# A change to a kernel

A Trainium2 kernel in raw Bass. Each change is traced through the code before it is run; then its result is given, and at the end why.

## The inputs

From the reference program:

~~~python
kernel_name = 'mk_perceiver_d1_seqx_r8_0c5f5b'
~~~

The reference program's inputs, by name, type and shape:

~~~text
x: float32 [4, 32, 256]
ctx_512: float32 [4, 512, 64]
L0_xattn_Wq: float32 [256, 256]
L0_xattn_Wkv_expand: float32 [512, 64]
L0_xattn_Wout: float32 [256, 256]
L0_attn_Wq: float32 [256, 256]
L0_attn_bq: float32 [256]
L0_attn_Bq: float32 [16, 256]
L0_attn_Aq: float32 [256, 16]
L0_attn_Wk: float32 [256, 256]
L0_attn_bk: float32 [256]
L0_attn_Bk: float32 [16, 256]
L0_attn_Ak: float32 [256, 16]
L0_attn_Wv: float32 [256, 256]
L0_attn_bv: float32 [256]
L0_attn_Bv: float32 [16, 256]
L0_attn_Av: float32 [256, 16]
L0_attn_Wo: float32 [256, 256]
L0_attn_bo: float32 [256]
L0_attn_Bo: float32 [16, 256]
L0_attn_Ao: float32 [256, 16]
L0_ffn_router_w: float32 [32, 256]
L0_ffn_expert_bias: float32 [32]
L0_ffn_gate_w: float32 [32, 128, 256]
L0_ffn_up_w: float32 [32, 128, 256]
L0_ffn_down_w: float32 [32, 256, 128]
L0_ffn_shared_gate_w: float32 [128, 256]
L0_ffn_shared_up_w: float32 [128, 256]
L0_ffn_shared_down_w: float32 [256, 128]
~~~

## The kernel

This version passes the check below. Parts that the changes do not touch are left out, as marked.

~~~python
from contextlib import ExitStack
import concourse.bass as bass
from concourse import mybir
F32 = mybir.dt.float32
BF16 = mybir.dt.bfloat16
F32R = mybir.dt.float32r
ALU = mybir.AluOpType
ACT = mybir.ActivationFunctionType
AX_X = mybir.AxisListType.X
B, S, D, L = 4, 32, 256, 64
T = B * S
DC = D // 128
NH, HD = 16, 16
G = 4
NG = NH // G
V1 = HD + 1
R = 16
LORA_SCALE = 8.0 / R
SM_SCALE = HD ** -0.5
E, I, K = 32, 128, 4
CLIP = 7.0
WARM = 6
EPS = 1e-5
PAIRS = E // 2
GU = 4 * I
PAIR = DC * GU + 2 * D
SLOTS = 8
RAW = 8
WHOLE = 4
HI_LO = ((0, 0), (0, 1), (1, 0))
SENTINEL = 3e38
TINY = 1e-30
IDENT, HMASK = 0, 128
CONSTS = HMASK + G
XWO, NEGIDENT = 0, DC * D
BIASQ = NEGIDENT + 128
BIASK, BIASV, BIASO, EBIAS = BIASQ + 2, BIASQ + 4, BIASQ + 6, BIASQ + 8
ROUTER = EBIAS + E
SMALL = ROUTER + DC * E
ONES, BO = 0, T
def raw_slot(p):
    return p if p < RAW else (p - WHOLE) % RAW
def build(nc, x, consts, mask, small, ctx_kv, x_wq, lora, rows, attn_w, shared_w, moe_w, out):
    with ExitStack() as ctx:
        def sb(name, shape, dt=F32):
            return ctx.enter_context(nc.sbuf_tensor(name, shape, dt))
        def pb(name):
            return ctx.enter_context(nc.psum_tensor(name, [128, 512], F32))
        def pb2(name):
            return ctx.enter_context(nc.psum_tensor(name, [128, 2, 512], F32))
        def sem(name):
            return ctx.enter_context(nc.semaphore(name))
        consts_sb = sb("consts_sb", [128, CONSTS])
        x_sb = sb("x_sb", [T, D])
        mask_sb = sb("mask_sb", [T, 128 + G * S], BF16)
        small_sb = sb("small_sb", [128, SMALL])
        ctx_sb = sb("ctx_sb", [2 * L, T + D])
        xwq_sb = sb("xwq_sb", [128, DC, D])
        lora_sb = sb("lora_sb", [128, 2 * D])
        rows_sb = sb("rows_sb", [1, T + D])
        aw_sb = sb("aw_sb", [128, 4, DC * D])
        shared_sb = sb("shared_sb", [128, DC * 2 * I + D])
        gu_raw = sb("gu_raw", [128, RAW, DC * GU])
        gu_w = sb("gu_w", [128, SLOTS, 2, DC * GU], F32R)
        dn_w = sb("dn_w", [128, PAIRS * 2 * D])
        ident = consts_sb[:, IDENT:IDENT + 128]
        hmask = consts_sb[:, HMASK:HMASK + G]
        xwo = small_sb[:, XWO:XWO + DC * D].rearrange("p (c n) -> p c n", c=DC)
        negident = small_sb[:, NEGIDENT:NEGIDENT + 128]
        minus_mean = sb("minus_mean", [128, 128])
        stats = sb("stats", [T, 3, 6])
        moments = sb("moments", [T, 3, 2])
        var_eps = sb("var_eps", [T, 3])
        rstd = sb("rstd", [T, 3])
        clip_at = sb("clip_at", [T, 2])
        inv_sqrt_power = sb("inv_sqrt_power", [T, 1])
        ln_floor = sb("ln_floor", [T, 1])
        xc = sb("xc", [T, D])
        xcT = sb("xcT", [128, DC, T])
        xcT2 = sb("xcT2", [128, DC, T])
        xnT = sb("xnT", [128, DC, T])
        xfT = sb("xfT", [128, DC, T])
        lora_v = sb("lora_v", [128, DC, D])
        bo_centred = sb("bo_centred", [128, DC])
        wo_sum = sb("wo_sum", [128, DC])
        wo_mean = sb("wo_mean", [128, DC])
        woc = sb("woc", [128, DC, D])
        qT = sb("qT", [128, 2, DC, T])
        k_heads = sb("k_heads", [128, DC, G, T])
# ... lines 90 to 109 left out
        inv_root = sb("inv_root", [T, E])
        score2 = sb("score2", [T, E + 1])
        key = sb("key", [T, E + K])
        top8 = sb("top8", [T, 8])
        replaced = sb("replaced", [T, E + K])
        weight = sb("weight", [T, E + 1])
        weight_sum = sb("weight_sum", [T, 2])
        gate = sb("gate", [T, E])
        gu_clip = sb("gu_clip", [T, 4, 2, 2, I])
        h = sb("h", [T, 2, 2, I])
        hT = sb("hT", [128, 2, 2, T])
        xnT_parts = sb("xnT_parts", [128, 2, DC, T], F32R)
        y_sb = sb("y_sb", [T, D])
        bE, bXT0, bXT1, bY = (pb(n) for n in ("bE", "bXT0", "bXT1", "bY"))
        bP = (pb2("bP0"), pb2("bP1"))
        bXT = (bXT0, bXT1)
        bLora = (bXT0, bXT1, bY, bE)
        bBO = bP[1][:, 1, 0:DC]
        bRB = bP[0][:, 0]
        bLogits, bShared = bXT1, bXT0
        bHT = (bXT1, bXT0)
        bGU = (bP[0][:, 0], bP[0][:, 1], bP[1][:, 0], bP[1][:, 1], bE)
        ld = {n: sem("ld_" + n) for n in ("x", "consts", "mask", "small", "ctx", "xwq", "lora", "rows", "aw_kq", "aw_vo", "shared")}
        ld_gu = [sem(f"ld_gu{p}") for p in range(PAIRS)]
        ld_dn = [sem(f"ld_dn{p}") for p in range(PAIRS)]
        zeroed = sem("zeroed")
        powers_set = sem("powers_set")
# ... lines 137 to 140 left out
        xc_ready = sem("xc_ready")
        ln_step = sem("ln_step")
        mean_ready = sem("mean_ready")
        var_ready = sem("var_ready")
        rstd_ready = [sem(f"rstd_ready{n}") for n in range(3)]
        rb_psum = sem("rb_psum")
        xt_psum = sem("xt_psum")
        xt0_ready = sem("xt0_ready")
        xt1_ready = sem("xt1_ready")
        xn_ready = sem("xn_ready")
# ... lines 151 to 164 left out
        clip_at_set = sem("clip_at_set")
# ... lines 166 to 192 left out
        root_ready = sem("root_ready")
        route_step = sem("route_step")
        gate_ready = sem("gate_ready")
        gu_ready = sem("gu_ready")
        clip_ready = sem("clip_ready")
        silu_ready = sem("silu_ready")
        h_ready = sem("h_ready")
        hT_psum = sem("hT_psum")
        hT_ready = sem("hT_ready")
        gu_hi_ready = sem("gu_hi_ready")
        gu_lo_ready = [sem(f"gu_lo_ready{c}") for c in range(DC)]
        y_done = sem("y_done")
        fin = sem("fin")
        stored = sem("stored")
        block = ctx.enter_context(nc.Block())
        @block.sync
        def _(sp):
            for name, dst, src in (("x", x_sb[:], x), ("xwq", xwq_sb[:], x_wq), ("mask", mask_sb[:], mask), ("lora", lora_sb[:], lora),
                                   ("aw_kq", aw_sb[:, 0:2], attn_w[:, 0:2]), ("small", small_sb[:], small),
                                   ("aw_vo", aw_sb[:, 2:4], attn_w[:, 2:4]), ("rows", rows_sb[:], rows)):
                sp.dma_start(dst, src).then_inc(ld[name], 16)
            def load_gu(p):
                if p >= RAW + WHOLE:
                    sp.wait_ge(gu_ready, p - RAW - WHOLE + 2)
                elif p >= RAW:
                    for c in range(DC):
                        sp.wait_ge(gu_lo_ready[c], p - RAW + 1)
                sp.dma_start(gu_raw[:, raw_slot(p)], moe_w[:, p * PAIR:p * PAIR + DC * GU]).then_inc(ld_gu[p], 16)
            def load_dn(p):
                sp.dma_start(dn_w[:, p * 2 * D:(p + 1) * 2 * D], moe_w[:, p * PAIR + DC * GU:(p + 1) * PAIR]
                             ).then_inc(ld_dn[p], 16)
            load_gu(WHOLE)
            load_gu(WHOLE + 1)
            load_gu(WHOLE + 2)
            load_gu(0)
            sp.dma_start(shared_sb[:], shared_w).then_inc(ld["shared"], 16)
            for p in range(1, WHOLE):
                load_gu(p)
            load_gu(WHOLE + 3)
            for p in range(WHOLE):
                load_dn(p)
            for p in range(RAW, PAIRS):
                load_gu(p)
                load_dn(p - RAW + WHOLE)
            for p in range(PAIRS - RAW + WHOLE, PAIRS):
                load_dn(p)
            sp.wait_ge(fin, 1)
            sp.dma_start(out, y_sb[:]).then_inc(stored, 16)
            sp.wait_ge(stored, 16)
        @block.gpsimd
        def _(pool):
            nc.gpsimd.memset(warm_sb[:], 1.0).then_inc(warm_set, 1)
            nc.gpsimd.memset(minus_mean[:], -1.0 / D).then_inc(powers_set, 1)
            nc.gpsimd.memset(inv_sqrt_power[:], -0.5).then_inc(powers_set, 1)
            nc.gpsimd.memset(ln_floor[:], 2.0 ** -64).then_inc(powers_set, 1)
            nc.gpsimd.memset(v_heads[:], 0.0).then_inc(zeroed, 1)
            nc.gpsimd.memset(key[:, E:E + K], SENTINEL).then_inc(zeroed, 1)
            nc.gpsimd.memset(score2[:, E:E + 1], 2e-20).then_inc(zeroed, 1)
            pool.wait_ge(zeroed, 3)
            for j in range(G):
                nc.gpsimd.memset(v_heads[j * S:(j + 1) * S, :, :, j, HD], 1.0).then_inc(zeroed, 1)
            pool.wait_ge(zeroed, 3 + G)
            pool.wait_ge(powers_set, 3)
            def inverse_sqrt(n):
                pool.wait_ge(var_ready, n + 1)
                nc.gpsimd.tensor_tensor(rstd[:, n:n + 1], var_eps[:, n:n + 1], inv_sqrt_power[:], ALU.pow
                                        ).then_inc(rstd_ready[n], 1)
            inverse_sqrt(0)
            pool.wait_ge(ld["aw_vo"], 16)
            for c in range(DC):
                cols = slice(c * D, (c + 1) * D)
                pool.wait_ge(lora_v_ready, c + 1)
                nc.gpsimd.tensor_tensor(aw_sb[:, 2, cols], aw_sb[:, 2, cols], lora_v[:, c], ALU.add
                                        ).then_inc(v_merged, 1)
            inverse_sqrt(1)
            pool.wait_ge(shift_ready, 2 * DC)
            def gu_low(p, c):
                pool.wait_ge(gu_hi_ready, p - WHOLE + 1)
                cols = slice(c * GU, (c + 1) * GU)
                nc.gpsimd.tensor_tensor(gu_w[:, p % SLOTS, 1, cols], gu_raw[:, raw_slot(p), cols],
                                        gu_w[:, p % SLOTS, 0, cols], ALU.subtract).then_inc(gu_lo_ready[c], 1)
            for p in range(WHOLE, PAIRS):
                for c in range(DC):
                    if (p, c) == (WHOLE + 2, 0):
                        inverse_sqrt(2)
                        pool.wait_ge(gate_ready, 1)
                    gu_low(p, c)
        @block.tensor
        def _(pe):
            aw = [aw_sb[:, m].rearrange("p (c n) -> p c n", c=DC) for m in range(4)]
            def merge_lora(m, c):
                r = slice(32 * m, 32 * m + R)
                nc.tensor.matmul(bLora[m][:, c * D:(c + 1) * D], lora_sb[r, c * 128:(c + 1) * 128], lora_sb[r, D:],
                                 start=True, stop=True).then_inc(lora_psum[m], 1)
            def project_T(which, c, w, x_t, done):
                for k in range(DC):
                    last = nc.tensor.matmul(bP[c][:, which, 0:T], w[:, k, c * 128:(c + 1) * 128], x_t[:, k, :],
                                            start=(k == 0), stop=(k == DC - 1))
                last.then_inc(done, 1)
            def values(bank, x_t, w, chunks, batches):
                for b in batches:
                    for k in range(chunks):
                        for j in range(G):
                            last = nc.tensor.matmul(
                                bank[j * S:(j + 1) * S, b * NG * HD:(b + 1) * NG * HD],
                                x_t(k)[:, b * S:(b + 1) * S],
                                w(k).rearrange("p (n j d) -> p n j d", j=G, d=HD)[:, :, j, :],
                                start=(k == 0), stop=(k == chunks - 1), skip_group_check=True)
                return last
            def scores(a, c):
                for g in range(2):
                    r = slice(64 * g, 64 * g + 64)
                    if a == 0:
                        nc.tensor.matmul(bP[c][:, g, 0:128], mask_sb[:, 0:128], mask_sb[:, 128:],
                                         start=True, stop=False, skip_group_check=True)
                for b in range(B):
                    for g in range(2):
                        r = slice(64 * g, 64 * g + 64)
                        nc.tensor.matmul(bP[c][b * S:(b + 1) * S, g, 0:G * S], qT[r, a, c, b * S:(b + 1) * S],
                                         k_heads[r, c, :, b * S:(b + 1) * S],
                                         start=(a == 1), stop=True, skip_group_check=True).then_inc(scores_ready, 1)
            def transpose_probs(a, c):
                pe.wait_ge(exp_ready, 2 * a + c + 1)
                for g in range(2):
                    last = nc.tensor.transpose(bP[c][:, 0, g * T:(g + 1) * T],
                                               probs[:, c, g * G * S:(g + 1) * G * S], ident)
                last.then_inc(probsT_psum, 1)
            def attend(a, c):
                for g in range(2):
                    for b in range(B):
                        last = nc.tensor.matmul(bP[c][b * S:(b + 1) * S, 1, g * G * V1:(g + 1) * G * V1],
                                                probsT[:, c, g, b * S:(b + 1) * S], v_heads[:, b, 2 * c + g],
                                                start=True, stop=True, skip_group_check=True)
                last.then_inc(pv_ready, 1)
            def transpose_heads(a, c):
                pe.wait_ge(heads_ready, 2 * a + c + 1)
                nc.tensor.transpose(bP[c][:, 0, 0:T], heads_out[:, a, c * 128:(c + 1) * 128], ident
                                    ).then_inc(headsT_psum, 1)
            def add_to_y(a, k, w):
                return nc.tensor.matmul(bY[:, 0:D], heads_outT[:, a, k, :], w[:, k, :],
                                        start=False, stop=(k == DC - 1), skip_group_check=True)
            def add_to_xt(a, k, w, c):
                return nc.tensor.matmul(bXT[c][:, 0:T], w[:, k, c * 128:(c + 1) * 128], heads_outT[:, a, k, :],
                                        start=False, stop=(k == DC - 1), skip_group_check=True)
# ... lines 337 to 341 left out
            for c in range(DC):
                nc.tensor.matmul(bP[c][:, 0, 0:T], ctx_sb[0:L, T + c * 128:T + (c + 1) * 128],
                                 ctx_sb[0:L, 0:T], start=True, stop=True).then_inc(k_psum, 1)
            pe.wait_ge(ld["consts"], 16)
            pe.wait_ge(xc_ready, 1)
            for c in range(DC):
                nc.tensor.transpose(bP[c][:, 1, 0:T], xc[:, c * 128:(c + 1) * 128], ident).then_inc(xc_psum, 1)
            values(bY, lambda k: ctx_sb[L:2 * L, 0:T], lambda k: ctx_sb[L:2 * L, T:T + D], 1, range(B)
                   ).then_inc(v_psum, 1)
# ... lines 351 to 381 left out
            def add_x_to_xt(c):
                nc.tensor.matmul(bXT[c][:, 0:T], x_sb[:, c * 128:(c + 1) * 128], ident, start=True, stop=False,
                                 skip_group_check=True)
# ... lines 385 to 393 left out
            for c in range(DC):
                nc.tensor.matmul(bXT[c][:, 0:T], moments[:, 1, 0:1].to_broadcast([T, 128]), negident,
                                 start=False, stop=True, skip_group_check=True).then_inc(xt_psum, 1)
            pe.wait_ge(rstd_ready[1], 1)
            nc.tensor.matmul(bRB[:, 0:T], rstd[:, 1:2].to_broadcast([T, 128]), ident, start=True, stop=True
                             ).then_inc(rb_psum, 1)
            nc.tensor.matmul(bBO, ident, small_sb[:, BIASO:BIASO + DC], start=True, stop=False)
            for k in range(DC):
                last = nc.tensor.matmul(bBO, minus_mean[:],
                                        small_sb[:, BIASO + k:BIASO + k + 1].to_broadcast([128, DC]),
                                        start=False, stop=(k == DC - 1))
            last.then_inc(bo_psum, 1)
            def values_part(batches):
                return values(bE, lambda k: xnT[:, k, :], lambda k: aw[2][:, k, :], DC, batches)
# ... lines 408 to 445 left out
            def gate_up_whole(n, k):
                return nc.tensor.matmul(bGU[n % 5][:, 0:GU], xfT[:, k, :], gu_raw[:, raw_slot(n - 1), k * GU:(k + 1) * GU],
                                        start=(k == 0), stop=(k == DC - 1))
            def gate_up(n):
                if n > 5:
                    pe.wait_ge(h_ready, n - 4)
                for k in range(DC):
                    if n <= WHOLE:
                        pe.wait_ge(ld_gu[n - 1], 16)
                        last = gate_up_whole(n, k)
                    else:
                        pe.wait_ge(gu_lo_ready[k], n - WHOLE)
                        for a, w in HI_LO:
                            last = nc.tensor.matmul(bGU[n % 5][:, 0:GU], xnT_parts[:, a, k, :],
                                                    gu_w[:, (n - 1) % SLOTS, w, k * GU:(k + 1) * GU],
                                                    start=(k == 0 and a == w == 0), stop=(k == DC - 1 and a == 1))
                last.then_inc(gu_ready, 1)
            def transpose_h(n, width=2):
                pe.wait_ge(h_ready, n + 1)
                for e in range(width):
                    last = nc.tensor.transpose(bHT[n % 2][:, e * T:(e + 1) * T], h[:, n % 2, e, :], ident)
                last.then_inc(hT_psum, 1)
            def down(n):
                pe.wait_ge(ld_dn[n - 1], 16)
                pe.wait_ge(hT_ready, n + 1)
                for e in range(2):
                    at = (n - 1) * 2 * D + e * D
                    last = nc.tensor.matmul(bY[:, 0:D], hT[:, n % 2, e, :], dn_w[:, at:at + D],
                                            start=False, stop=(n == PAIRS and e == 1), skip_group_check=True)
                last.then_inc(y_done, 1)
            pe.wait_ge(ld_gu[0], 16)
            pe.wait_ge(xf0_ready, 1)
            gate_up_whole(1, 0)
            pe.wait_ge(xf1_ready, 1)
            for k in range(DC):
                last = nc.tensor.matmul(bLogits[:, 0:E], xfT[:, k, :], small_sb[:, ROUTER + k * E:ROUTER + (k + 1) * E],
                                        start=(k == 0), stop=(k == DC - 1))
            last.then_inc(logits_ready, 1)
            gate_up_whole(1, 1).then_inc(gu_ready, 1)
            pe.wait_ge(ld["shared"], 16)
            for k in range(DC):
                last = nc.tensor.matmul(bShared[:, 0:2 * I], xfT[:, k, :], shared_sb[:, k * 2 * I:(k + 1) * 2 * I],
                                        start=(k == 0), stop=(k == DC - 1))
            last.then_inc(gu_ready, 1)
            for n in range(2, WHOLE + 1):
                gate_up(n)
            pe.wait_ge(xt_lo_ready, 1)
            gate_up(WHOLE + 1)
            transpose_h(0, width=1)
            transpose_h(1)
            pe.wait_ge(hT_ready, 1)
            pe.wait_ge(ln_step, 3)
            nc.tensor.matmul(bY[:, 0:D], hT[:, 0, 0, :], shared_sb[:, DC * 2 * I:], start=False, stop=False,
                             skip_group_check=True).then_inc(y_done, 1)
            for n in range(2, PAIRS + 1):
                if n + 4 <= PAIRS:
                    gate_up(n + 4)
                transpose_h(n)
                down(n - 1)
            down(PAIRS)
        @block.scalar
        def _(act):
            act.dma_start(ctx_sb[:], ctx_kv).then_inc(ld["ctx"], 16)
            act.dma_start(consts_sb[:], consts).then_inc(ld["consts"], 16)
            nc.scalar.preload_act_table_set("natural_log_exp_and_others")
            def exp_half(a, c):
                act.wait_ge(shift_ready, 2 * a + c + 1)
                if (a, c) == (0, 0):
                    act.wait_ge(rstd_ready[0], 1)
                nc.scalar.activation(probs[:, c], shifted[:, c], ACT.Exp, scale=(SM_SCALE if a else rstd[:, 0:1])
                                     ).then_inc(exp_ready, 1)
            def copy_v(j, src):
                r = slice(j * S, (j + 1) * S)
                return nc.scalar.activation(v_heads[r, :, :, j, 0:HD],
                                            src[r, 0:D].rearrange("p (b n d) -> p b n d", n=NG, d=HD), ACT.Copy)
            def copy_probsT(a):
                act.wait_ge(probsT_psum, 2 * a + 2)
                nc.scalar.activation(probsT[:, 1], bP[1][:, 0, 0:DC * T], ACT.Copy).then_inc(probsT_act_ready, 1)
            def copy_lora_v(c):
                act.wait_ge(lora_psum[2], DC)
                nc.scalar.activation(lora_v[:, c], bY[:, c * D:(c + 1) * D], ACT.Copy, scale=LORA_SCALE
                                     ).then_inc(lora_v_ready, 1)
            def gu_high(p):
                act.wait_ge(ld_gu[p], 16)
                if p - WHOLE >= SLOTS:
                    act.wait_ge(gu_ready, p - SLOTS + 2)
                nc.scalar.activation(gu_w[:, p % SLOTS, 0], gu_raw[:, raw_slot(p)], ACT.Copy).then_inc(gu_hi_ready, 1)
            for c, done in ((0, xc0_ready), (1, xc1_ready)):
                act.wait_ge(xc_psum, c + 1)
                nc.scalar.activation(xcT[:, c], bP[c][:, 1, 0:T], ACT.Copy).then_inc(done, 1)
            act.wait_ge(zeroed, 3 + G)
            act.wait_ge(v_psum, 1)
            copy_v(0, bY)
            for c in range(DC):
                act.wait_ge(q_psum, c + 1)
                nc.scalar.activation(qT[:, 0, c], bP[c][:, 1, 0:T], ACT.Copy).then_inc(q_ready, 1)
            copy_v(1, bY).then_inc(v_act_ready, 1)
            exp_half(0, 0)
            exp_half(0, 1)
            copy_lora_v(0)
            copy_probsT(0)
            copy_lora_v(1)
            for c in range(DC):
                act.wait_ge(headsT_psum, c + 1)
                nc.scalar.activation(heads_outT[:, 0, c], bP[c][:, 0, 0:T], ACT.Copy).then_inc(headsT_ready, 1)
            gu_high(WHOLE)
            act.wait_ge(xt_psum, 1)
            nc.scalar.activation(xcT2[:, 0], bXT0[:, 0:T], ACT.Copy).then_inc(xt0_ready, 1)
            act.wait_ge(bo_psum, 1)
            nc.scalar.activation(bo_centred[:], bBO, ACT.Copy).then_inc(bo_ready, 1)
            act.wait_ge(lora_merged, 5)
            nc.scalar.activation(wo_mean[:], wo_sum[:], ACT.Copy, scale=-1.0 / D).then_inc(wo_mean_ready, 1)
            act.wait_ge(wo_mean_ready, 1)
            for k in range(DC):
                nc.scalar.activation(woc[:, k], aw_sb[:, 3, k * D:(k + 1) * D], ACT.Identity, bias=wo_mean[:, k:k + 1]
                                     ).then_inc(woc_ready, 1)
            for c in range(DC):
# ... lines 563 to 579 left out
            act.wait_ge(xf0_ready, 1)
            nc.scalar.activation(xnT_parts[:, 0], xfT[:], ACT.Copy).then_inc(xt_hi_ready, 1)
            act.wait_ge(rstd_ready[2], 1)
            act.wait_ge(logits_ready, 1)
# ... lines 584 to 596 left out
            nc.scalar.preload_act_table(ACT.Silu)
            def silu_unit(n):
                act.wait_ge(clip_ready, n + 1)
                width = 2 if n else 1
                bank = bGU[n % 5] if n else bShared
                dst = bank[:, 0:width * 2 * I].rearrange("p (e w i) -> p e w i", e=width, w=2)[:, :, 0, :]
                nc.scalar.activation(dst, gu_clip[:, n % 4, 0:width, 0, :], ACT.Silu, scale=rstd[:, 2:3]
                                     ).then_inc(silu_ready, 1)
            def hT_unit(n, width=2):
                act.wait_ge(hT_psum, n + 1)
                nc.scalar.activation(hT[:, n % 2, 0:width], bHT[n % 2][:, 0:width * T], ACT.Copy
                                     ).then_inc(hT_ready, 1)
            gu_high(WHOLE + 2)
            silu_unit(0)
            silu_unit(1)
            gu_high(WHOLE + 3)
            hT_unit(0, width=1)
            for n in range(1, PAIRS):
                silu_unit(n + 1)
                if n + 3 + WHOLE < PAIRS:
                    gu_high(n + 3 + WHOLE)
                hT_unit(n)
            hT_unit(PAIRS)
        @block.vector
        def _(dve):
            links = {"route": 0}
            def link(ins, which, s):
                links[which] += 1
                ins.then_inc(s, 1)
                dve.wait_ge(s, links[which])
            def mean_and_variance(n):
                dve.wait_ge(ln_step, n + 1)
                nc.vector.bn_aggr(moments[:, n], stats[:, n]).then_inc(mean_ready, 1)
                dve.wait_ge(mean_ready, n + 1)
                scale = 1.0 if n else SM_SCALE ** -2
                nc.vector.tensor_scalar(var_eps[:, n:n + 1], moments[:, n, 1:2], scale, EPS * scale, ALU.mult, ALU.add
                                        ).then_inc(var_ready, 1)
            def spread_keys(a, c):
                dve.wait_ge(k_psum, DC * a + c + 1)
                src = bP[c][:, 0, 0:T].unsqueeze(1).to_broadcast([128, G, T])
                mask = hmask.unsqueeze(2).to_broadcast([128, G, T])
                if a == 0:
                    ins = nc.vector.tensor_tensor(k_heads[:, c], src, mask, ALU.mult)
                else:
                    ins = nc.vector.scalar_tensor_tensor(k_heads[:, c], src, small_sb[:, BIASK + c:BIASK + c + 1],
                                                         mask, ALU.add, ALU.mult)
                ins.then_inc(k_ready, 1)
            def shift_half(a, c):
                dve.wait_ge(scores_ready, 8 * (2 * a + c + 1))
                sc = bP[c][:, :, 0:G * S].rearrange("p g (j k) -> p g j k", k=S)
                nc.vector.tensor_reduce(row_max[:, a, c], sc, AX_X, ALU.max).then_inc(max_ready, 1)
                dve.wait_ge(max_ready, 2 * a + c + 1)
                nc.vector.tensor_tensor(shifted[:, c].rearrange("p (g j k) -> p g j k", g=2, k=S), sc,
                                        row_max[:, a, c].unsqueeze(3).to_broadcast([T, 2, G, S]), ALU.subtract
                                        ).then_inc(shift_ready, 1)
            def copy_probsT(a):
                dve.wait_ge(probsT_psum, 2 * a + 1)
                nc.vector.tensor_copy(probsT[:, 0], bP[0][:, 0, 0:DC * T]).then_inc(probsT_dve_ready, 1)
            def copy_v(j, src):
                r = slice(j * S, (j + 1) * S)
                return nc.vector.tensor_copy(v_heads[r, :, :, j, 0:HD],
                                             src[r, 0:D].rearrange("p (b n d) -> p b n d", n=NG, d=HD))
            def merge_lora(m, c):
                cols = slice(c * D, (c + 1) * D)
                dve.wait_ge(lora_psum[m], DC)
                nc.vector.scalar_tensor_tensor(aw_sb[:, m, cols], bLora[m][:, cols], LORA_SCALE, aw_sb[:, m, cols],
                                               ALU.mult, ALU.add,
                                               accum_out=(wo_sum[:, c:c + 1] if m == 3 else None)
                                               ).then_inc(lora_merged, 1)
            def merge_lora_whole(m):
                dve.wait_ge(lora_psum[m], DC)
                nc.vector.scalar_tensor_tensor(aw_sb[:, m], bLora[m][:], LORA_SCALE, aw_sb[:, m], ALU.mult, ALU.add
                                               ).then_inc(lora_merged, 1)
            def normalise_heads(a, c):
                dve.wait_ge(pv_ready, 2 * a + c + 1)
                o = bP[c][:, 1, 0:2 * G * V1].rearrange("p (h d) -> p h d", h=2 * G)
                hs = slice(c * 2 * G, (c + 1) * 2 * G)
                nc.vector.reciprocal(inv_sum[:, a, hs], o[:, :, HD]).then_inc(inv_ready, 1)
                dve.wait_ge(inv_ready, 2 * a + c + 1)
                nc.vector.tensor_tensor(
                    heads_out[:, a, c * 128:(c + 1) * 128].rearrange("p (h d) -> p h d", d=HD), o[:, :, 0:HD],
                    inv_sum[:, a, hs].unsqueeze(2).to_broadcast([T, 2 * G, HD]), ALU.mult
                    ).then_inc(heads_ready, 1)
            dve.wait_ge(ld["x"], 16)
            nc.vector.bn_stats(stats[:, 0], x_sb[:]).then_inc(ln_step, 1)
            mean_and_variance(0)
            nc.vector.tensor_scalar(xc[:], x_sb[:], moments[:, 0, 0:1], None, ALU.subtract).then_inc(xc_ready, 1)
            dve.wait_ge(ld["consts"], 16)
            spread_keys(0, 0)
            spread_keys(0, 1)
            dve.wait_ge(zeroed, 3 + G)
            dve.wait_ge(v_psum, 1)
            copy_v(2, bY)
            copy_v(3, bY).then_inc(v_dve_ready, 1)
            shift_half(0, 0)
            shift_half(0, 1)
# ... lines 693 to 697 left out
            merge_lora(0, 1)
            merge_lora_whole(1)
            dve.wait_ge(y_psum, 1)
            nc.vector.bn_stats(stats[:, 1], bY[:, 0:D]).then_inc(ln_step, 1)
            mean_and_variance(1)
            dve.wait_ge(ld["aw_vo"], 16)
            merge_lora(3, 0)
            merge_lora(3, 1)
            dve.wait_ge(xt_psum, 2)
            nc.vector.tensor_copy(xcT2[:, 1], bXT1[:, 0:T]).then_inc(xt1_ready, 1)
            dve.wait_ge(rb_psum, 1)
            dve.wait_ge(xt0_ready, 1)
            dve.wait_ge(xt1_ready, 1)
            nc.vector.tensor_tensor(xnT[:], xcT2[:], bRB[:, 0:T].unsqueeze(1).to_broadcast([128, DC, T]), ALU.mult
                                    ).then_inc(xn_ready, 1)
            spread_keys(1, 0)
            spread_keys(1, 1)
            shift_half(1, 0)
            shift_half(1, 1)
            copy_probsT(1)
            dve.wait_ge(v_psum, 2)
            copy_v(2, bE)
            copy_v(3, bE).then_inc(v_dve_ready, 1)
# ... lines 721 to 729 left out
            dve.wait_ge(y_psum, 2)
            nc.vector.bn_stats(stats[:, 2], bY[:, 0:D]).then_inc(ln_step, 1)
            mean_and_variance(2)
            dve.wait_ge(xf0_ready, 1)
            dve.wait_ge(xt_hi_ready, 1)
            nc.vector.tensor_tensor(xnT_parts[:, 1], xfT[:], xnT_parts[:, 0], ALU.subtract).then_inc(xt_lo_ready, 1)
            def clip(n):
                width = 2 if n else 1
                bank = bGU[n % 5] if n else bShared
                dve.wait_ge(gu_ready, max(2, n + 1))
                nc.vector.tensor_scalar(gu_clip[:, n % 4, 0:width], bank[:, 0:width * 2 * I],
                                        clip_at[:, 0:1], clip_at[:, 1:2], ALU.min, ALU.max).then_inc(clip_ready, 1)
            def step(ins):
                link(ins, "route", route_step)
            dve.wait_ge(rstd_ready[2], 1)
            for w, bound in enumerate((CLIP, -CLIP)):
                nc.vector.scalar_tensor_tensor(clip_at[:, w:w + 1], var_eps[:, 2:3], bound, rstd[:, 2:3],
                                               ALU.mult, ALU.mult).then_inc(clip_at_set, 1)
            dve.wait_ge(abs_ready, 1)
            step(nc.vector.tensor_scalar(logits_sb[:], bLogits[:, 0:E], rstd[:, 2:3], None, ALU.mult))
            dve.wait_ge(one_plus_ready, 1)
            step(nc.vector.tensor_scalar(den[:], one_plus[:], -1.0, TINY, ALU.add, ALU.add))
            step(nc.vector.reciprocal(den[:], den[:]))
            step(nc.vector.tensor_tensor(den[:], den[:], e_abs[:], ALU.mult))
            dve.wait_ge(ln_ready, 1)
            step(nc.vector.scalar_tensor_tensor(ratio[:], ln_one_plus[:], TINY, den[:], ALU.add, ALU.mult))
            nc.vector.scalar_tensor_tensor(softplus[:], logits_sb[:], 0.0, ratio[:], ALU.max, ALU.add
                                           ).then_inc(softplus_ready, 1)
            dve.wait_ge(clip_at_set, 2)
            clip(0)
            dve.wait_ge(ln_softplus_ready, 1)
            nc.vector.scalar_tensor_tensor(half_power[:], logits_sb[:], -100.0, ln_softplus[:], ALU.max, ALU.min
                                           ).then_inc(half_power_ready, 1)
            clip(1)
            dve.wait_ge(root_ready, 1)
            step(nc.vector.reciprocal(inv_root[:], root[:]))
            step(nc.vector.tensor_tensor(inv_root[:], inv_root[:], softplus[:], ALU.mult))
            dve.wait_ge(zeroed, 3)
            step(nc.vector.tensor_tensor(score2[:, 0:E], inv_root[:], root[:], ALU.add))
            step(nc.vector.scalar_tensor_tensor(key[:, 0:E], score2[:, 0:E], 0.5, small_sb[:, EBIAS:EBIAS + E],
                                                ALU.mult, ALU.add))
            step(nc.vector.max(top8[:], key[:]))
            step(nc.vector.match_replace(replaced[:], top8[:], key[:], -SENTINEL))
            step(nc.vector.scalar_tensor_tensor(weight[:], replaced[:, 0:E + 1], -SENTINEL, score2[:],
                                                ALU.is_equal, ALU.mult, accum_out=weight_sum[:, 0:1]))
            step(nc.vector.reciprocal(weight_sum[:, 1:2], weight_sum[:, 0:1]))
            nc.vector.tensor_scalar(gate[:], weight[:, 0:E], weight_sum[:, 1:2], rstd[:, 2:3], ALU.mult, ALU.mult
                                    ).then_inc(gate_ready, 1)
            def gate_h(n):
                dve.wait_ge(silu_ready, n + 1)
                if n >= 2:
                    dve.wait_ge(hT_psum, n - 1)
                bank = bGU[n % 5] if n else bShared
                for e in range(2 if n else 1):
                    weight_e = gate[:, (n - 1) * 2 + e:(n - 1) * 2 + e + 1] if n else rstd[:, 2:3]
                    last = nc.vector.scalar_tensor_tensor(h[:, n % 2, e], gu_clip[:, n % 4, e, 1, :], weight_e,
                                                          bank[:, e * 2 * I:e * 2 * I + I], ALU.mult, ALU.mult)
                last.then_inc(h_ready, 1)
            gate_h(0)
            dve.wait_ge(gate_ready, 1)
            gate_h(1)
            clip(2)
            for n in range(2, PAIRS):
                clip(n + 1)
                gate_h(n)
            gate_h(PAIRS)
            dve.wait_ge(y_done, PAIRS + 1)
            nc.vector.tensor_copy(y_sb[:], bY[:, 0:D]).then_inc(fin, 1)
def kernel(**inputs):
    import ml_dtypes
    import numpy as np
    import concourse.bacc as bacc
    from concourse.bass_utils import run_bass_kernel_spmd
    v = {n: np.asarray(a) for n, a in inputs.items()}
    def chunked(w):
        return w.T.reshape(DC, 128, w.shape[0]).transpose(1, 0, 2)
    x = v["x"].reshape(T, D)
    consts = np.zeros((128, CONSTS), np.float32)
    consts[:, IDENT:IDENT + 128] = np.eye(128, dtype=np.float32)
    consts[:, HMASK:HMASK + G] = np.arange(128)[:, None] // HD % G == np.arange(G)[None, :]
    causal = np.zeros((128, 128 + G * S), np.float32)
    causal[:, 0:128] = np.eye(128)
    hidden = np.arange(S)[None, :] > (np.arange(T) % S)[:, None]
    causal[:, 128:] = np.tile(np.where(hidden, -1e30, 0.0), (1, G))
    small = np.zeros((128, SMALL), np.float32)
    small[:, XWO:XWO + DC * D] = chunked(v["L0_xattn_Wout"]).reshape(128, -1)
    small[:, NEGIDENT:NEGIDENT + 128] = -np.eye(128, dtype=np.float32)
    for at, name in ((BIASQ, "q"), (BIASK, "k"), (BIASV, "v"), (BIASO, "o")):
        small[:, at:at + DC] = v["L0_attn_b" + name].reshape(DC, 128).T
    small[:, EBIAS:EBIAS + E] = v["L0_ffn_expert_bias"][None, :]
    small[:, ROUTER:] = chunked(v["L0_ffn_router_w"]).reshape(128, DC * E)
    w_kv = v["L0_xattn_Wkv_expand"].T
    ctx = v["ctx_512"][:, :S].reshape(T, L).T
    ctx_kv = np.concatenate([np.concatenate([ctx, w_kv[:, :D]], axis=1), np.concatenate([ctx, w_kv[:, D:]], axis=1)])
    lora = np.zeros((4, 32, 2 * D), np.float32)
    for m, name in enumerate("kqvo"):
        lora[m, :R, :D] = v["L0_attn_B" + name]
        lora[m, :R, D:] = v["L0_attn_A" + name].T
    lora = lora.reshape(128, 2 * D)
    rows = np.concatenate([np.ones(T, np.float32), v["L0_attn_bo"]])[None, :]
    attn_w = np.stack([chunked(v["L0_attn_W" + m]).reshape(128, DC * D) for m in "kqvo"], axis=1)
    shared_gu = np.concatenate([chunked(v["L0_ffn_shared_gate_w"]), chunked(v["L0_ffn_shared_up_w"])], axis=2)
    shared = np.concatenate([shared_gu.reshape(128, -1), v["L0_ffn_shared_down_w"].T], axis=1)
    gu = np.stack([v["L0_ffn_gate_w"], v["L0_ffn_up_w"]], axis=1)
    gu = gu.reshape(PAIRS, GU, DC, 128).transpose(3, 0, 2, 1).reshape(128, PAIRS, DC * GU)
    dn = v["L0_ffn_down_w"].transpose(2, 0, 1).reshape(128, PAIRS, 2 * D)
    moe = np.concatenate([gu, dn], axis=2).reshape(128, -1)
    arrays = {"x": x, "consts": consts, "mask": causal.astype(ml_dtypes.bfloat16), "small": small, "ctx_kv": ctx_kv, "x_wq": chunked(v["L0_xattn_Wq"]),
              "lora": lora, "rows": rows, "attn_w": attn_w, "shared_w": shared, "moe_w": moe}
    arrays = {n: np.ascontiguousarray(a) for n, a in arrays.items()}
    nc = bacc.Bacc("TRN2", target_bir_lowering=False, num_devices=1)
    args = {n: nc.dram_tensor(n + "_dram", a.shape, mybir.dt.from_np(a.dtype), kind="ExternalInput").ap()
            for n, a in arrays.items()}
    out = nc.dram_tensor("out_dram", (T, D), F32, kind="ExternalOutput").ap()
    build(nc, out=out, **args)
    r = run_bass_kernel_spmd(nc, [{n + "_dram": a for n, a in arrays.items()}], core_ids=[0])
    return r.results[0]["out_dram"].reshape(B, S, D)
~~~

## The check

Each version is built for the chip and then run in the instruction-level simulator with its race detector on. The run must end, and the outputs must be finite and agree with the reference within bounds. A version can fail by a data race, a semaphore race, a deadlock, NaN or inf, wrong values, a read of memory that it has not written, or a refusal by the build. The simulator fills memory that was never written with NaN and refuses most reads of bytes that still belong to an earlier tile. The race detector takes semaphore waits and drains, with what follows from them, as order. Queue order serves between TensorE's matmuls and transposes, except in the row-tile case below; on another engine it does not order a compute instruction's write after an earlier compute instruction's read, whatever the distance. It also counts as data races, when nothing orders them, two engines on one PSUM bank and 32-partition quadrant, reads included; two matmuls from different row tiles of one tiling mode into one bank and quadrant; and two Pool instructions in which different Q7 cores both read or both write the same 16 partitions, the cores being counted from each operand's start partition. A wait on an engine's compute instruction covers its earlier compute instructions. Most reads of SBUF or PSUM bytes last written under another tensor's name are refused, padding included.

## Change 1, to the kernel above

~~~diff
--- before.py
+++ after.py
@@ -19,7 +19,7 @@
 SM_SCALE = HD ** -0.5
 E, I, K = 32, 128, 4
 CLIP = 7.0
-WARM = 6
+WARM = 8
 EPS = 1e-5
 PAIRS = E // 2
 GU = 4 * I
@@ -27,6 +27,9 @@
 SLOTS = 8
 RAW = 8
 WHOLE = 4
+LAST = 8
+FIRST = PAIRS - LAST
+DN_DVE = 3
 HI_LO = ((0, 0), (0, 1), (1, 0))
 SENTINEL = 3e38
 TINY = 1e-30
@@ -63,6 +66,9 @@
         gu_raw = sb("gu_raw", [128, RAW, DC * GU])
         gu_w = sb("gu_w", [128, SLOTS, 2, DC * GU], F32R)
         dn_w = sb("dn_w", [128, PAIRS * 2 * D])
+        def dn_part(i, w):
+            at = i % 2 * 2 * D
+            return gu_w[:, (FIRST + i // 2) % SLOTS, w, at:at + 2 * D]
         ident = consts_sb[:, IDENT:IDENT + 128]
         hmask = consts_sb[:, HMASK:HMASK + G]
         xwo = small_sb[:, XWO:XWO + DC * D].rearrange("p (c n) -> p c n", c=DC)
@@ -77,7 +83,6 @@
         ln_floor = sb("ln_floor", [T, 1])
         xc = sb("xc", [T, D])
         xcT = sb("xcT", [128, DC, T])
-        xcT2 = sb("xcT2", [128, DC, T])
         xnT = sb("xnT", [128, DC, T])
         xfT = sb("xfT", [128, DC, T])
         lora_v = sb("lora_v", [128, DC, D])
@@ -116,10 +121,10 @@
         weight_sum = sb("weight_sum", [T, 2])
         gate = sb("gate", [T, E])
         gu_clip = sb("gu_clip", [T, 4, 2, 2, I])
-        h = sb("h", [T, 2, 2, I])
-        hT = sb("hT", [128, 2, 2, T])
+        h = sb("h", [T, 4, 2, I])
+        hT = sb("hT", [128, 3, 2, T])
+        hT_parts = sb("hT_parts", [128, 3, 2, 2, T], F32R)
         xnT_parts = sb("xnT_parts", [128, 2, DC, T], F32R)
-        y_sb = sb("y_sb", [T, D])
         bE, bXT0, bXT1, bY = (pb(n) for n in ("bE", "bXT0", "bXT1", "bY"))
         bP = (pb2("bP0"), pb2("bP1"))
         bXT = (bXT0, bXT1)
@@ -199,6 +204,10 @@
         h_ready = sem("h_ready")
         hT_psum = sem("hT_psum")
         hT_ready = sem("hT_ready")
+        hT_low_ready = sem("hT_low_ready")
+        dn_hi_ready = sem("dn_hi_ready")
+        dn_lo_dve_ready = sem("dn_lo_dve_ready")
+        dn_lo_pool_ready = sem("dn_lo_pool_ready")
         gu_hi_ready = sem("gu_hi_ready")
         gu_lo_ready = [sem(f"gu_lo_ready{c}") for c in range(DC)]
         y_done = sem("y_done")
@@ -237,7 +246,7 @@
             for p in range(PAIRS - RAW + WHOLE, PAIRS):
                 load_dn(p)
             sp.wait_ge(fin, 1)
-            sp.dma_start(out, y_sb[:]).then_inc(stored, 16)
+            sp.dma_start(out, x_sb[:]).then_inc(stored, 16)
             sp.wait_ge(stored, 16)
         @block.gpsimd
         def _(pool):
@@ -277,6 +286,11 @@
                         inverse_sqrt(2)
                         pool.wait_ge(gate_ready, 1)
                     gu_low(p, c)
+            for i in range(DN_DVE, LAST):
+                pool.wait_ge(dn_hi_ready, i + 1)
+                at = (FIRST + i) * 2 * D
+                nc.gpsimd.tensor_tensor(dn_part(i, 1), dn_w[:, at:at + 2 * D], dn_part(i, 0), ALU.subtract
+                                        ).then_inc(dn_lo_pool_ready, 1)
         @block.tensor
         def _(pe):
             aw = [aw_sb[:, m].rearrange("p (c n) -> p c n", c=DC) for m in range(4)]
@@ -462,16 +476,33 @@
                 last.then_inc(gu_ready, 1)
             def transpose_h(n, width=2):
                 pe.wait_ge(h_ready, n + 1)
+                if n >= 2:
+                    pe.wait_ge(hT_ready, n - 1)
+                if n - 2 > FIRST:
+                    pe.wait_ge(hT_low_ready, n - 2 - FIRST)
                 for e in range(width):
-                    last = nc.tensor.transpose(bHT[n % 2][:, e * T:(e + 1) * T], h[:, n % 2, e, :], ident)
+                    last = nc.tensor.transpose(bHT[n % 2][:, e * T:(e + 1) * T], h[:, n % 4, e, :], ident)
                 last.then_inc(hT_psum, 1)
             def down(n):
-                pe.wait_ge(ld_dn[n - 1], 16)
-                pe.wait_ge(hT_ready, n + 1)
-                for e in range(2):
-                    at = (n - 1) * 2 * D + e * D
-                    last = nc.tensor.matmul(bY[:, 0:D], hT[:, n % 2, e, :], dn_w[:, at:at + D],
-                                            start=False, stop=(n == PAIRS and e == 1), skip_group_check=True)
+                if n <= FIRST:
+                    pe.wait_ge(ld_dn[n - 1], 16)
+                    pe.wait_ge(hT_ready, n + 1)
+                    for e in range(2):
+                        at = (n - 1) * 2 * D + e * D
+                        last = nc.tensor.matmul(bY[:, 0:D], hT[:, n % 3, e, :], dn_w[:, at:at + D],
+                                                start=False, stop=False, skip_group_check=True)
+                else:
+                    i = n - 1 - FIRST
+                    if i < DN_DVE:
+                        pe.wait_ge(dn_lo_dve_ready, i + 1)
+                    else:
+                        pe.wait_ge(dn_lo_pool_ready, i - DN_DVE + 1)
+                    pe.wait_ge(hT_low_ready, i + 1)
+                    for e in range(2):
+                        for a, w in HI_LO:
+                            last = nc.tensor.matmul(bY[:, 0:D], hT_parts[:, n % 3, a, e, :],
+                                                    dn_part(i, w)[:, e * D:(e + 1) * D], start=False,
+                                                    stop=(n == PAIRS and e == a == 1), skip_group_check=True)
                 last.then_inc(y_done, 1)
             pe.wait_ge(ld_gu[0], 16)
             pe.wait_ge(xf0_ready, 1)
@@ -493,15 +524,17 @@
             gate_up(WHOLE + 1)
             transpose_h(0, width=1)
             transpose_h(1)
-            pe.wait_ge(hT_ready, 1)
-            pe.wait_ge(ln_step, 3)
-            nc.tensor.matmul(bY[:, 0:D], hT[:, 0, 0, :], shared_sb[:, DC * 2 * I:], start=False, stop=False,
-                             skip_group_check=True).then_inc(y_done, 1)
             for n in range(2, PAIRS + 1):
                 if n + 4 <= PAIRS:
                     gate_up(n + 4)
                 transpose_h(n)
-                down(n - 1)
+                if n == 2:
+                    pe.wait_ge(ln_step, 3)
+                    nc.tensor.matmul(bY[:, 0:D], hT[:, 0, 0, :], shared_sb[:, DC * 2 * I:], start=False, stop=False,
+                                     skip_group_check=True).then_inc(y_done, 1)
+                else:
+                    down(n - 2)
+            down(PAIRS - 1)
             down(PAIRS)
         @block.scalar
         def _(act):
@@ -550,7 +583,7 @@
                 nc.scalar.activation(heads_outT[:, 0, c], bP[c][:, 0, 0:T], ACT.Copy).then_inc(headsT_ready, 1)
             gu_high(WHOLE)
             act.wait_ge(xt_psum, 1)
-            nc.scalar.activation(xcT2[:, 0], bXT0[:, 0:T], ACT.Copy).then_inc(xt0_ready, 1)
+            nc.scalar.activation(xcT[:, 0], bXT0[:, 0:T], ACT.Copy).then_inc(xt0_ready, 1)
             act.wait_ge(bo_psum, 1)
             nc.scalar.activation(bo_centred[:], bBO, ACT.Copy).then_inc(bo_ready, 1)
             act.wait_ge(lora_merged, 5)
@@ -604,19 +637,29 @@
                                      ).then_inc(silu_ready, 1)
             def hT_unit(n, width=2):
                 act.wait_ge(hT_psum, n + 1)
-                nc.scalar.activation(hT[:, n % 2, 0:width], bHT[n % 2][:, 0:width * T], ACT.Copy
-                                     ).then_inc(hT_ready, 1)
+                dst = hT[:, n % 3, 0:width] if n <= FIRST else hT_parts[:, n % 3, 0]
+                nc.scalar.activation(dst, bHT[n % 2][:, 0:width * T], ACT.Copy).then_inc(hT_ready, 1)
+            def dn_high(i):
+                p = FIRST + i
+                act.wait_ge(ld_dn[p], 16)
+                act.wait_ge(gu_ready, FIRST + i // 2 + 2)
+                nc.scalar.activation(dn_part(i, 0), dn_w[:, p * 2 * D:(p + 1) * 2 * D], ACT.Copy
+                                     ).then_inc(dn_hi_ready, 1)
             gu_high(WHOLE + 2)
             silu_unit(0)
             silu_unit(1)
             gu_high(WHOLE + 3)
             hT_unit(0, width=1)
-            for n in range(1, PAIRS):
-                silu_unit(n + 1)
+            silu_unit(2)
+            for n in range(1, PAIRS + 1):
+                if n + 2 <= PAIRS:
+                    silu_unit(n + 2)
                 if n + 3 + WHOLE < PAIRS:
                     gu_high(n + 3 + WHOLE)
                 hT_unit(n)
-            hT_unit(PAIRS)
+                if FIRST <= n < FIRST + LAST // 2:
+                    dn_high(2 * (n - FIRST))
+                    dn_high(2 * (n - FIRST) + 1)
         @block.vector
         def _(dve):
             links = {"route": 0}
@@ -704,11 +747,11 @@
             merge_lora(3, 0)
             merge_lora(3, 1)
             dve.wait_ge(xt_psum, 2)
-            nc.vector.tensor_copy(xcT2[:, 1], bXT1[:, 0:T]).then_inc(xt1_ready, 1)
+            nc.vector.tensor_copy(xcT[:, 1], bXT1[:, 0:T]).then_inc(xt1_ready, 1)
             dve.wait_ge(rb_psum, 1)
             dve.wait_ge(xt0_ready, 1)
             dve.wait_ge(xt1_ready, 1)
-            nc.vector.tensor_tensor(xnT[:], xcT2[:], bRB[:, 0:T].unsqueeze(1).to_broadcast([128, DC, T]), ALU.mult
+            nc.vector.tensor_tensor(xnT[:], xcT[:], bRB[:, 0:T].unsqueeze(1).to_broadcast([128, DC, T]), ALU.mult
                                     ).then_inc(xn_ready, 1)
             spread_keys(1, 0)
             spread_keys(1, 1)
@@ -737,6 +780,8 @@
                 width = 2 if n else 1
                 bank = bGU[n % 5] if n else bShared
                 dve.wait_ge(gu_ready, max(2, n + 1))
+                if n >= 4:
+                    dve.wait_ge(h_ready, n - 3)
                 nc.vector.tensor_scalar(gu_clip[:, n % 4, 0:width], bank[:, 0:width * 2 * I],
                                         clip_at[:, 0:1], clip_at[:, 1:2], ALU.min, ALU.max).then_inc(clip_ready, 1)
             def step(ins):
@@ -777,24 +822,40 @@
                                     ).then_inc(gate_ready, 1)
             def gate_h(n):
                 dve.wait_ge(silu_ready, n + 1)
-                if n >= 2:
-                    dve.wait_ge(hT_psum, n - 1)
+                if n >= 4:
+                    dve.wait_ge(hT_psum, n - 3)
                 bank = bGU[n % 5] if n else bShared
                 for e in range(2 if n else 1):
                     weight_e = gate[:, (n - 1) * 2 + e:(n - 1) * 2 + e + 1] if n else rstd[:, 2:3]
-                    last = nc.vector.scalar_tensor_tensor(h[:, n % 2, e], gu_clip[:, n % 4, e, 1, :], weight_e,
+                    last = nc.vector.scalar_tensor_tensor(h[:, n % 4, e], gu_clip[:, n % 4, e, 1, :], weight_e,
                                                           bank[:, e * 2 * I:e * 2 * I + I], ALU.mult, ALU.mult)
                 last.then_inc(h_ready, 1)
             gate_h(0)
             dve.wait_ge(gate_ready, 1)
             gate_h(1)
             clip(2)
-            for n in range(2, PAIRS):
-                clip(n + 1)
+            clip(3)
+            def hT_low(n):
+                dve.wait_ge(hT_ready, n + 1)
+                nc.vector.tensor_tensor(hT_parts[:, n % 3, 1], bHT[n % 2][:, 0:2 * T].rearrange("p (e t) -> p e t", e=2),
+                                        hT_parts[:, n % 3, 0], ALU.subtract).then_inc(hT_low_ready, 1)
+            def dn_low(i):
+                at = (FIRST + i) * 2 * D
+                dve.wait_ge(dn_hi_ready, i + 1)
+                nc.vector.tensor_tensor(dn_part(i, 1), dn_w[:, at:at + 2 * D], dn_part(i, 0), ALU.subtract
+                                        ).then_inc(dn_lo_dve_ready, 1)
+            for n in range(2, PAIRS + 1):
+                if n + 2 <= PAIRS:
+                    clip(n + 2)
                 gate_h(n)
-            gate_h(PAIRS)
+                if n - 2 > FIRST:
+                    hT_low(n - 2)
+                if FIRST < n <= FIRST + DN_DVE:
+                    dn_low(n - 1 - FIRST)
+            hT_low(PAIRS - 1)
+            hT_low(PAIRS)
             dve.wait_ge(y_done, PAIRS + 1)
-            nc.vector.tensor_copy(y_sb[:], bY[:, 0:D]).then_inc(fin, 1)
+            nc.vector.tensor_copy(x_sb[:], bY[:, 0:D]).then_inc(fin, 1)
 def kernel(**inputs):
     import ml_dtypes
     import numpy as np
~~~

### Trace

**1. Hunks in order.**
- `WARM` goes 6 to 8. New constants are LAST=8, FIRST=8, DN_DVE=3.
- `dn_part(i, w)` gives a 512-column half of `gu_w` slot (8+i//2)%8 = i//2, so slots 0..3.
- `xcT2` and `y_sb` go. `h` has 4 slots, `hT` 3, and `hT_parts` [128,3,2,2,T] F32R is new.
- Four semaphores are added: `hT_low_ready`, `dn_hi_ready`, `dn_lo_dve_ready`, `dn_lo_pool_ready`.
- SP stores `x_sb`.
- Pool gains `dn` low parts for i=3..7.
- PE: `transpose_h` gains two waits, `down` splits at n=8, and `down` lags by two; the shared matmul moves into the loop at n==2.
- ACT: `xcT[:, 0]` replaces `xcT2`; `silu_unit` runs two ahead; `dn_high` is added.
- DVE: `xcT[:, 1]`; `clip` waits on `h_ready` and runs two ahead; `gate_h` waits on `hT_psum`; `hT_low` and `dn_low` are added; the output goes to `x_sb`.

**2. Counters.** `gu_ready`: `gate_up_whole(1, 1)` gives 1, shared 2, and gate_up(n) gives n+1 from n=2. h_ready, hT_psum, hT_ready, silu_ready and clip_ready are all m+1 after unit m. `hT_low_ready` is m-8 after hT_low(m), starting at m=9.

**3. Are the recycled `gu_w` slots free when `dn_high` writes?** Slot i//2 last held p=8+i//2, read by gate_up(9+i//2), which gives gu_ready 10+i//2. The wait is `FIRST + i // 2 + 2` = 10+i//2. For i=0 it is 10, gate_up(9); for i=7 it is 13, gate_up(12), slot 3. Later gu_high calls (p=12..15) use slots 4..7. Pool's earlier `gu_low` write and its read of the high half are covered because gate_up waited on `gu_lo_ready[k]` for both k. The low halves, written by DVE or Pool, follow `dn_hi_ready` i+1, so they inherit that order. Columns: at = 0 or 512, width 512 of 1024. `act.wait_ge(gu_ready, FIRST + i // 2 + 2)` closes this.

**4. The `bHT` banks.** transpose_h(n) overwrites the bank of n-2. hT_unit(n-2) is covered by `hT_ready, n - 1`. hT_low(n-2) for n=11 needs hT_low(9): count 1 = 11-2-8. For n=16 it is 6, hT_low(14). ACT and DVE both read the bank, but hT_low(n) waits for hT_ready n+1, and ACT's next access to that bank needs transpose_h(n+2), itself after hT_low(n). No collision between engines remains. The first uses, n=0 on bXT1 and n=1 on bXT0, follow h_ready 1 and 2, after logits and shared were consumed (the DVE logits step follows `abs_ready`).

**5. The three-deep `hT` and `hT_parts`.** hT_unit(n) writes slot n%3, last read by down(n-3). PE's trip n-1 issues down(n-3), before transpose_h(n), and hT_psum n+1 covers PE's earlier instructions. At n=3, slot 0 was read by the shared matmul in trip 2. At n=16, slot 1 was read by down(13) in trip 15. hT_low(n) follows hT_unit(n), so its half has the same order.

**6. Is the removed `pe.wait_ge(hT_ready, 1)` still supplied?** The shared matmul now runs after transpose_h(2), whose new wait is hT_ready ≥ 1, so hT_unit(0) is done. `ln_step` 3 is kept before bY is written.

**7. `h` and `gu_clip`.** gate_h(n) writes slot n%4; the reader transpose_h(n-4) gives hT_psum n-3, which is the wait. clip(n) writes over gu_clip of n-4: h_ready n-3 means gate_h(n-4) finished, and that followed silu(n-4). clip(2) and clip(3) reach fresh slots. The bank for gate_up(n) is that of n-5, guarded by h_ready n-4. Silu two ahead writes its own bank after its clip. All covered.

**8. Deadlock, early trips.** ACT's hT_unit(0) precedes silu(2): it needs transpose_h(0), after gate_up(5), which needs Pool's p=4 low parts, `xt_lo_ready` and gu_high(4); none waits on silu(2). DVE after gate_h(1) does clip(2) and clip(3) (gu_ready 3, 4), then clip(4) with h_ready 1, and gate_h(2) needs silu(2), which needs clip(2). PE trip 2: gate_up(6) needs h_ready 2.

**9. Deadlock, middle.**
- DVE trip 9: clip(11), gate_h(9), dn_low(0). It needs dn_high(0), which ACT issues in trip 8 after silu(10) (clip(10), DVE trip 8) and hT_unit(8) (gate_h(8)).
- DVE trip 11: gate_h(11) needs silu(11), ACT trip 9, which needs clip(11), DVE trip 9. hT_low(9) needs hT_unit(9), ACT trip 9. dn_low(2) needs dn_hi 3, ACT trip 9's first `dn_high`.
- PE trip 11: gate_up(15) needs h_ready 11 and p=14 low parts, whose gu_high(14) is ACT trip 7. transpose_h(11) needs h_ready 12 and hT_low 1; down(9) needs dn_lo_dve 1.
- ACT trip 11: hT_unit(11) needs only those.

**10. Deadlock, end.** clip(16) in DVE trip 14 needs gate_up(16), PE trip 12, needing h_ready 12. down(12) has i=3 and needs dn_lo_pool 1. Pool reaches it after gu_low(15), whose gu_high is ACT trip 8, and dn_hi 4 from ACT trip 9. transpose_h(16) needs hT_low 6, given in DVE trip 16 before hT_low(15) and hT_low(16), and needs hT_unit(14). down(16) needs hT_low 8. y_done totals 1+16=17 = PAIRS+1. Every wait has an earlier source.

**11. `xcT` reuse.** Its old readers are query projections on PE; the lines that call them are left out, but q_psum is awaited by ACT before, and xt_psum comes later on PE. Both new writes wait on `xt_psum`. The readers of the new contents wait for xt0_ready and xt1_ready. Whether an unseen line names `xcT2` cannot be seen.

**12. `x_sb` as output.** DVE's own read-then-write needs a wait: bn_stats is waited through ln_step, and the xc read incremented `xc_ready`, which PE awaits, so `y_done` carries it. PE's reads precede y_done. The store follows `fin`. An unseen reader on ACT or Pool cannot be excluded, though none is suggested.

**13. Operands.** Down's new matmuls take F32R on both sides, both written by engines as F32R, as in gate_up. hT_low has one PSUM input, which the Trainium skill's PSUM page allows (at most one for VectorE). Pool touches only SBUF, satisfying that page's rule on GpSimd. Shapes: [128,2,128] on all three operands. `stop` at e==a==1 is the last issue. The three product terms keep precision as gate_up does.

**14. Space.** Added 2048+1024+6144, removed 2048: net 7 KiB. The visible large tensors plus modest others give about 200 KiB, below the 208 usable by the SBUF page; the left-out allocations prevent an exact total. `WARM`'s use is in left-out lines.

**15. Weighing.** No fault is met on the printed lines. The riskiest new access is `dn_high` writing into `gu_w` slots 0..3, closed by `act.wait_ge(gu_ready, FIRST + i // 2 + 2)`; the next is the `bHT` reuse, closed by `hT_low_ready`. The forecast is that it will pass, with left-out lines the residual risk.

Verdict before the run: it passes the check (chance of passing: 87 in 100).

### Result

The version passed the check.

## Why change 1 passed

A near version failed with a data race:

~~~text
RaceCondition: Single-core race (core 0)
WRITE(gu_clip) without proper synchronization with prior op READ(gu_clip) which is DVE instruction #67, but this WRITE is only synchronized with DVE instructions through #66.
Prior Instruction I-1066 : DVE TensorScalarPtr wait:S[silu_ready]>=1 out=[dt.float32@h_set:[[1024, 128], [1, 128]]] in=[dt.float32@gu_clip_set+128:[[2048, 128], [1, 128]], dt.float32@rstd_set+2:[[3, 128], [1, 1]], dt.float32@bXT0_set:[[512, 128], [1, 128]]] op0=AluOpType.mult reverse0=False op1=AluOpType.mult reverse1=False apply_transpose=False is_tensor_scalar_addr=False is_scalar_tensor_tensor=True is_tensor_tensor_scan=False negate_second_output=False  update:S[h_ready]++1
[cut]
~~~

From that version to this one:

~~~diff
--- before.py
+++ after.py
@@ -781,4 +781,6 @@
                 bank = bGU[n % 5] if n else bShared
                 dve.wait_ge(gu_ready, max(2, n + 1))
+                if n >= 4:
+                    dve.wait_ge(h_ready, n - 3)
                 nc.vector.tensor_scalar(gu_clip[:, n % 4, 0:width], bank[:, 0:width * 2 * I],
                                         clip_at[:, 0:1], clip_at[:, 1:2], ALU.min, ALU.max).then_inc(clip_ready, 1)
~~~

The tightest place is `gu_clip[:, n % 4]`. `clip(n)` overwrites on DVE the slot that `gate_h(n - 4)` read on DVE. By the check's stated rule, queue order on an engine other than TensorE does not order a write after an earlier read, so a wait is needed.

The kernel before had one indirectly. `clip(n)` came after `gate_h(n - 2)`, whose `dve.wait_ge(hT_psum, n - 1)` with that index gives `hT_psum` n-3. That is `transpose_h(n - 4)`, itself after `gate_h(n - 4)`. The change weakens this to `if n >= 4` with `n - 3`, and calls `clip(n + 2)` one trip earlier. `clip(4)` then follows only `gu_ready` 5, and `gate_up(4)` waits for no `h_ready`.

The two added lines, `if n >= 4:` and `dve.wait_ge(h_ready, n - 3)`, restore the order: `h_ready` 1 for `clip(4)`, 13 for `clip(16)`. Without them the near run names a prior read with `wait:S[silu_ready]>=1`, `gu_clip_set+128`, `bXT0_set` and `h_ready` as update. That is `gate_h(0)`; the writer is likely `clip(4)`, the next user of slot 0, since the message does not print it. Whether a chip would show the hazard was not run.

The trace in hindsight. Step 7 decided it: it named the `gu_clip` reuse and closed it with `h_ready` n-3, the very wait whose absence fails in the near version. Step 15 ranked `dn_high` and the `bHT` reuse as riskier and left that wait out of the ranking.



The counts in steps 2 to 5 and 8 to 10 recount correctly, as does the net 7 KiB of step 14. Steps 11, 12 and 14 rested on left-out lines, and the total of about 200 KiB was an estimate. The pass settles for the check that nothing unseen still names `xcT2` or `y_sb`, that the tensors fit, and that no unordered `x_sb` reader remained.

To carry over. When a pipelined producer on one engine is moved a trip earlier, or a wait elsewhere in its loop is relaxed, recount for each rotating buffer which wait proves the last same-engine read of the slot finished, because that wait may have been guarding a buffer it does not name.
